# A change to a kernel

A Trainium2 kernel in Tile for eight cores. Each change is traced through the code before it is run; then its result is given, and at the end why.

## The inputs

From the reference program:

~~~python
kernel_name = 'mk_perceiver_d1_seqx_r4_8a0a61'
~~~

The reference program's inputs, by name, type and shape, before any split over the cores:

~~~text
x: bfloat16 [8, 64, 256]
ctx_1024: bfloat16 [8, 1024, 256]
L0_xattn_Wq: bfloat16 [256, 256]
L0_xattn_Wkv: bfloat16 [32, 256]
L0_xattn_Wc: bfloat16 [256, 256]
L0_attn_wq: bfloat16 [1024, 256]
L0_attn_wk: bfloat16 [1024, 256]
L0_attn_wv: bfloat16 [1024, 256]
L0_attn_wo: bfloat16 [256, 1024]
L0_ffn_rW1: bfloat16 [128, 256]
L0_ffn_rb1: bfloat16 [128]
L0_ffn_ln_g: bfloat16 [128]
L0_ffn_ln_b: bfloat16 [128]
L0_ffn_rW2: bfloat16 [8, 128]
L0_ffn_rb2: bfloat16 [8]
L0_ffn_qW: bfloat16 [8, 256, 256]
L0_ffn_qb: bfloat16 [8, 256]
L0_ffn_kW: bfloat16 [8, 256, 256]
L0_ffn_kb: bfloat16 [8, 256]
L0_ffn_vW: bfloat16 [8, 256, 256]
L0_ffn_vb: bfloat16 [8, 256]
L0_ffn_oW: bfloat16 [8, 256, 256]
L0_ffn_ob: bfloat16 [8, 256]
~~~

## The kernel

This version passes the check below.

~~~python
import numpy as np
import ml_dtypes
import concourse.bass as bass
from concourse import mybir
BF = mybir.dt.bfloat16
F32 = mybir.dt.float32
U16 = mybir.dt.uint16
U32 = mybir.dt.uint32
ACT = mybir.ActivationFunctionType
ALU = mybir.AluOpType
AX = mybir.AxisListType
ENG = mybir.EngineType
NEG = -1.0e30
def input_shard_spec():
    b = ("core_a", "core_b", "hbm")
    return {"x": (b, None, None), "ctx_1024": (b, None, None)}
def _consts():
    p = np.arange(128)[:, None]
    k = np.arange(64)
    two = np.arange(2)[None]
    c128 = np.concatenate([np.eye(128), (p // 32) % 2 == two, (p // 16) % 2 == two], axis=1)
    ind = np.zeros((8, 4, 128))
    for i in range(4):
        for a in range(2):
            ind[2 * i + a, i, 64 * a:64 * a + 64] = 1.0
    nm = np.where(k[None] > k[:, None], NEG, 0.0)
    tri = np.concatenate([nm, nm.T], axis=1)
    bf = lambda a: a.astype(ml_dtypes.bfloat16)
    return bf(c128), bf(ind.reshape(8, 512)), bf(tri)
def kernel(tc, ins, outs):
    nc = tc.nc
    out = outs[0]
    c128, cind, ctri = (nc.inline_tensor(a, name=f"kc{i}") for i, a in enumerate(_consts()))
    from contextlib import ExitStack
    with ExitStack() as st:
        wp = st.enter_context(tc.tile_pool(name="w", bufs=1))
        sp = st.enter_context(tc.tile_pool(name="s", bufs=2))
        pp = st.enter_context(tc.tile_pool(name="pp", bufs=2, space=bass.MemoryType.PSUM))
        p1 = st.enter_context(tc.tile_pool(name="p1", bufs=1, space=bass.MemoryType.PSUM))
        nc.scalar.preload_act_table_set("natural_log_exp_and_others")
        HF = (slice(0, 64), slice(64, 128))
        xd = wp.tile([64, 256], BF, name="xd")
        nc.sync.dma_start(out=xd[:], in_=ins["x"][0, :, :])
        cb = wp.tile([128, 132], BF, name="cb")
        nc.scalar.dma_start(out=cb[:], in_=c128[:, :])
        ident = cb[:, 0:128]
        def tload(name, src, rows, cols):
            t = wp.tile([128, cols // 128, rows], BF, name=name)
            nc.sync.dma_start_transpose(out=t[:], in_=src)
            return t
        WqT = tload("WqT", ins["L0_xattn_Wq"][:, :], 256, 256)
        ctxT = tload("ctxT", ins["ctx_1024"][0, :, :], 1024, 256)
        WkvT = tload("WkvT", ins["L0_xattn_Wkv"][:, :], 32, 256)
        WcT = tload("WcT", ins["L0_xattn_Wc"][:, :], 256, 256)
        wkT = tload("wkT", ins["L0_attn_wk"][:, :], 1024, 256)
        wqT = tload("wqT", ins["L0_attn_wq"][:, :], 1024, 256)
        wvT = tload("wvT", ins["L0_attn_wv"][:, :], 1024, 256)
        woT = tload("woT", ins["L0_attn_wo"][:, :], 256, 1024)
        rW1T = tload("rW1T", ins["L0_ffn_rW1"][:, :], 128, 256)
        eT = []
        for h in range(2):
            d = {}
            for n in ("q", "k", "v", "o"):
                d[n] = tload(f"{n}WT{h}", ins[f"L0_ffn_{n}W"][4 * h:4 * h + 4, :, :].rearrange("e o i -> (e o) i"), 1024, 256)
            for g in range(2):
                eT.append({n: t[:, :, 512 * g:512 * g + 512] for n, t in d.items()})
        dz = wp.tile([128, 128], BF, name="dz")
        nc.vector.memset(dz[:], 0.0)
        epst = wp.tile([128, 1], F32, name="epst")
        nc.vector.memset(epst[:], 1e-5)
        indr = wp.tile([128, 4, 128], BF, name="indr")
        nc.gpsimd.memset(indr[:], 0.0)
        Bt = wp.tile([128, 256], BF, name="Bt")
        nc.gpsimd.memset(Bt[:], 0.0)
        Ct = wp.tile([128, 128], BF, name="Ct")
        nc.gpsimd.memset(Ct[:], 0.0)
        iota = wp.tile([128, 512], U16, name="iota")
        nc.gpsimd.iota(iota[:], pattern=[[1, 512]], base=0, channel_multiplier=0)
        for rh in range(2):
            nc.gpsimd.dma_start(out=indr[64 * rh:64 * rh + 8].rearrange("p a b -> p (a b)"), in_=cind[:, :])
        identf = wp.tile([128, 128], F32, name="identf")
        nc.gpsimd.tensor_copy(identf[:], ident)
        nident = wp.tile([128, 128], BF, name="nident")
        nc.gpsimd.tensor_scalar(nident[:], ident, -1.0, None, op0=ALU.mult)
        maskq = wp.tile([128, 2, 64], BF, name="maskq")
        nc.gpsimd.tensor_copy(maskq[:], cb[:, 128:130].unsqueeze(2).to_broadcast([128, 2, 64]))
        mask2 = wp.tile([128, 2, 64], BF, name="mask2")
        nc.gpsimd.tensor_copy(mask2[:], cb[:, 130:132].unsqueeze(2).to_broadcast([128, 2, 64]))
        V2x = wp.tile([128, 2, 16], BF, name="V2x")
        nc.gpsimd.memset(V2x[:], 0.0)
        mpad = []
        for i in range(7):
            t = wp.tile([128, 128], BF, name=f"mpad{i}")
            nc.gpsimd.memset(t[:], 0.0)
            mpad.append(t)
        o32 = wp.tile([128, 32], BF, name="o32")
        nc.gpsimd.memset(o32[:], 0.0)
        for par in range(2):
            nc.gpsimd.memset(o32[HF[par], 16 * par:16 * par + 16], 1.0)
        ones = wp.tile([128, 128], BF, name="ones")
        nc.gpsimd.memset(ones[:], 1.0)
        identd = wp.tile([64, 2, 64], BF, name="identd")
        nc.gpsimd.tensor_copy(identd[:], cb[0:64, 0:64].unsqueeze(1).to_broadcast([64, 2, 64]))
        tri = wp.tile([64, 128], BF, name="tri")
        nc.gpsimd.dma_start(out=tri[:], in_=ctri[:, :])
        for i, n in enumerate(("qb", "kb", "vb", "ob")):
            nc.gpsimd.dma_start(out=Bt[8 * i:8 * i + 8, :], in_=ins[f"L0_ffn_{n}"][:, :])
        for i, n in enumerate(("rb1", "ln_g", "ln_b")):
            nc.gpsimd.dma_start(out=Ct[i:i + 1, :], in_=ins[f"L0_ffn_{n}"][None, :])
        nc.gpsimd.dma_start(out=Ct[3:4, 0:8], in_=ins["L0_ffn_rb2"][None, :])
        nc.gpsimd.dma_start(out=Ct[8:16, :], in_=ins["L0_ffn_rW2"][:, :])
        i8 = wp.tile([64, 8], F32, name="i8")
        nc.gpsimd.tensor_copy(i8[:], iota[0:64, 0:8])
        V2e = []
        for i in range(2):
            t = wp.tile([128, 2, 8, 2, 16], BF, name=f"V2e{i}")
            nc.gpsimd.memset(t[:], 0.0)
            V2e.append(t)
        acc = p1.tile([128, 512], F32, name="acc", tag="acc")
        xs = acc[0:64, 0:256]
        def psum(shape, dt=F32):
            return pp.tile(shape, dt, name="proj", tag="proj")
        def bank(shape, tag, dt=F32):
            return p1.tile(shape, dt, name=f"b{tag}", tag=tag)
        def mm(o, l, r, start=False):
            nc.tensor.matmul(o, l, r, start=start, stop=True, skip_group_check=True)
        def warm(n, start=False):
            for i in range(n):
                mm(acc[:, 256:384], dz[:], dz[:], start=start and i == 0)
        def layernorm(src, n, P):
            stt = sp.tile([P, 6], F32, name="bst")
            nc.vector.bn_stats(out=stt[:], in_=src)
            ag = sp.tile([P, 2], F32, name="bag")
            nc.vector.bn_aggr(out=ag[:], in_=stt[:])
            r = sp.tile([P, 1], F32, name="rstd")
            nc.scalar.activation(r[:], ag[:, 1:2], ACT.Ln, bias=epst[0:P, :])
            nc.scalar.activation(r[:], r[:], ACT.Exp, scale=-0.5)
            y = sp.tile([P, n], BF, name=f"ln{n}")
            nc.vector.tensor_scalar(y[:], src, ag[:, 0:1], r[:, 0:1], op0=ALU.subtract, op1=ALU.mult)
            return y
        def ln_T(src, name, fill):
            y = layernorm(src, 256, 64)
            warm(fill)
            ps = bank([128, 2, 64], "O")
            for c in range(2):
                mm(ps[:, c, :], y[:, c * 128:(c + 1) * 128], ident[0:64, 0:64], start=(c == 0))
            t = wp.tile([128, 2, 64], BF, name=name)
            nc.vector.tensor_copy(t[:], ps[:])
            return t
        def neg_T(mp, ps, eng=None):
            mm(ps, mp[:], nident[:], start=True)
            t = sp.tile([128, 128], BF, name="mT")
            if eng is None:
                nc.vector.tensor_copy(t[:], ps)
            else:
                nc.scalar.copy(t[:], ps)
            return t
        def rows_max(S, mp, n):
            nc.vector.tensor_reduce(mp[:].rearrange("p (b c) -> p b c", b=2)[:, :, 0:n],
                                    S[:, :, 0:64 * n].rearrange("p b (a k) -> p b a k", k=64), axis=AX.X, op=ALU.max)
        def recip(den, shape):
            l = sp.tile(shape, F32, name="lnden")
            nc.scalar.activation(l[:], den, ACT.Ln)
            r = sp.tile(shape, F32, name="rden")
            nc.scalar.activation(r[:], l[:], ACT.Exp, scale=-1.0)
            return r
        order = tc.manual_schedule(engines={ENG.PE})
        order.__enter__()
        warm(44, start=True)
        xT = ln_T(xd[:], "xT1", 0)
        mm(xs, ident[0:64, 0:64], xd[:], start=True)
        qp = psum([128, 2, 64])
        for c in range(2):
            for k in range(2):
                mm(qp[:, c, :], WqT[:, k, c * 128:(c + 1) * 128], xT[:, k, :], start=(c == 0 and k == 0))
        qpT = wp.tile([128, 2, 64], BF, name="qpT")
        nc.vector.tensor_copy(qpT[:], qp[:])
        warm(6)
        sc = bank([128, 2, 512], "A")
        for c in range(2):
            for h in range(2):
                mm(sc[HF[h], 0, :], qpT[:, c, :], ctxT[:, c, h * 512:(h + 1) * 512], start=(c == 0))
        mkv = bank([128, 8, 32], "B")
        for i in range(8):
            for c in range(2):
                mm(mkv[:, i, :], ctxT[:, c, i * 128:(i + 1) * 128], WkvT[:, c, :], start=(i == 0 and c == 0))
        Qx = wp.tile([128, 2, 2, 64], BF, name="Qx")
        nc.gpsimd.tensor_tensor(Qx[:], qpT[:].unsqueeze(2).to_broadcast([128, 2, 2, 64]),
                                maskq[:].unsqueeze(1).to_broadcast([128, 2, 2, 64]), op=ALU.mult)
        mkr = wp.tile([128, 8, 8, 16], BF, name="mkr")
        nc.scalar.copy(mkr[:], mkv[:, :, 0:16].unsqueeze(2).to_broadcast([128, 8, 8, 16]))
        mvs = wp.tile([128, 8, 16], BF, name="mvs")
        nc.scalar.copy(mvs[:], mkv[:, :, 16:32])
        mx8 = sp.tile([128, 8], F32, name="mx8")
        nc.vector.max(out=mx8[:], in_=sc[:, 0, :])
        ix8 = sp.tile([128, 8], U32, name="ix8")
        nc.vector.max_index(out=ix8[:], in_max=mx8[:], in_values=sc[:, 0, :])
        wps = psum([128, 2, 64])
        nc.tensor.transpose(wps[:].rearrange("p a b -> p (a b)"), mx8[:, 0:1].to_broadcast([128, 128]), identf[:])
        w1s = sp.tile([128, 64], F32, name="w1s")
        nc.scalar.copy(w1s[:], wps[:, 1, :])
        ixf = sp.tile([128, 1], F32, name="ixf")
        nc.vector.tensor_copy(ixf[:], ix8[:, 0:1])
        oh = wp.tile([128, 512], BF, name="oh")
        nc.vector.tensor_scalar(oh[:], iota[:], ixf[:, 0:1], None, op0=ALU.is_equal)
        win = wp.tile([128, 2, 64], BF, name="win")
        nc.vector.tensor_tensor(win[:, 0, :], wps[:, 0, :], w1s[:], op=ALU.is_ge)
        nc.vector.tensor_tensor(win[:, 1, :], wps[:, 0, :], w1s[:], op=ALU.is_lt)
        warm(14)
        ohp = bank([128, 4, 128], "O", BF)
        for i in range(4):
            nc.tensor.transpose(ohp[:, i, :], oh[:, i * 128:(i + 1) * 128], ident)
        ohT = wp.tile([128, 4, 128], BF, name="ohT")
        nc.vector.tensor_tensor(ohT[:], ohp[:], win[:].rearrange("p a b -> p (a b)").unsqueeze(1).to_broadcast([128, 4, 128]), op=ALU.mult)
        warm(6)
        mk = psum([128, 64])
        for i in range(8):
            mm(mk[:], mkr[:, i].rearrange("p a b -> p (a b)"), ohT[:, i % 4, HF[i // 4]], start=(i == 0))
        mv = psum([128, 16])
        for i in range(8):
            for par in range(2):
                mm(mv[HF[par], :], ohT[:, i % 4, HF[i // 4]], mvs[:, i, :], start=(i == 0))
        K2x = wp.tile([128, 2, 64], BF, name="K2x")
        nc.vector.tensor_tensor(K2x[:], mk[:].unsqueeze(1).to_broadcast([128, 2, 64]), mask2[:], op=ALU.mult)
        for par in range(2):
            nc.scalar.copy(V2x[HF[par], par, :], mv[HF[par], :])
        S = bank([128, 2, 512], "A")
        for c in range(2):
            for rh in range(2):
                mm(S[:, rh, c * 128:(c + 1) * 128], Qx[HF[rh], c], K2x[HF[rh]], start=(c == 0))
        rows_max(S, mpad[0], 4)
        ST = bank([128, 2, 512], "B")
        for rh in range(2):
            mm(ST[:, rh, 0:256], K2x[HF[rh]], Qx[HF[rh]], start=True)
        warm(8)
        mT = neg_T(mpad[0], S[:, 0, 0:128])
        warm(2)
        for c in range(2):
            for rh in range(2):
                mm(ST[:, rh, c * 128:(c + 1) * 128], indr[HF[rh], c], mT[HF[rh]])
        PT = sp.tile([128, 2, 2, 2, 64], BF, name="PTx")
        nc.scalar.activation(PT[:].rearrange("p r a b c -> p r (a b c)"), ST[:, :, 0:256], ACT.Exp, scale=0.25)
        Sa = bank([128, 2, 512], "A")
        identd_ = identd[:].rearrange("p a b -> p (a b)")
        for a in range(2):
            mm(Sa[:, a, 0:256], identd_, tri[:, 0:64].unsqueeze(1).to_broadcast([64, 4, 64]), start=True)
        warm(4)
        O = bank([128, 2, 256], "O")
        V2xf = V2x[:].rearrange("p a b -> p (a b)")
        for jj in range(4):
            mm(O[32 * jj:32 * jj + 32, 1, 0:128], o32[:], PT[:, jj // 2, :, jj % 2, :], start=True)
        for jj in range(4):
            mm(O[32 * jj:32 * jj + 32, 0, 0:128], V2xf, PT[:, jj // 2, :, jj % 2, :])
        R = recip(O[:, 1, 0:128], [128, 128])
        OTx = wp.tile([128, 2, 64], BF, name="OTx")
        nc.vector.tensor_tensor(OTx[:].rearrange("p a b -> p (a b)"), O[:, 0, 0:128], R[:], op=ALU.mult)
        STa = bank([128, 2, 512], "B")
        for a in range(2):
            mm(STa[:, a, 0:256], identd_, tri[:, 64:128].unsqueeze(1).to_broadcast([64, 4, 64]), start=True)
        warm(6)
        for c in range(2):
            mm(xs, OTx[:, c, :], WcT[:, c, :])
        warm(10)
        xT2 = ln_T(xs, "xT2", 10)
        warm(3)
        kq = []
        for W in (wkT, wqT):
            t = psum([128, 8, 64])
            for j in range(8):
                for k in range(2):
                    mm(t[:, j, :], W[:, k, j * 128:(j + 1) * 128], xT2[:, k, :], start=(j == 0 and k == 0))
            s = wp.tile([128, 8, 64], BF, name="kT" if W is wkT else "qT")
            nc.scalar.copy(s[:, 0:4, :], t[:, 0:4, :])
            nc.vector.tensor_copy(s[:, 4:8, :], t[:, 4:8, :])
            kq.append(s)
        KT, QT = kq
        va = bank([128, 512], "O")
        for k in range(2):
            wv = wvT[:, k, :].rearrange("p (j b a d) -> p j b a d", j=4, b=2, a=2)
            for jp in range(2):
                mm(va[HF[jp], :], xT2[:, k, :], wv[:, :, jp], start=(k == 0))
        for j in range(8):
            jp, jj = j % 2, j // 2
            for a in range(2):
                mm(Sa[HF[jp], a, jj * 64:(jj + 1) * 64], QT[HF[a], j, :], KT[HF[a], j, :])
        rows_max(Sa, mpad[1], 4)
        V2a = wp.tile([128, 4, 2, 64], BF, name="V2a")
        nc.scalar.copy(V2a[:].rearrange("p a b c -> p (a b c)"), va[:])
        for j in range(8):
            jp, jj = j % 2, j // 2
            for a in range(2):
                mm(STa[HF[jp], a, jj * 64:(jj + 1) * 64], KT[HF[a], j, :], QT[HF[a], j, :])
        warm(8)
        mTa = neg_T(mpad[1], Sa[:, 0, 0:128])
        warm(2)
        for jj in range(4):
            for jp in range(2):
                for a in range(2):
                    mm(STa[HF[jp], a, jj * 64:(jj + 1) * 64], ident[HF[a], 64 * a + jj:64 * a + jj + 1].to_broadcast([64, 64]),
                       mTa[HF[a], 64 * jp:64 * jp + 64])
        PTa = sp.tile([128, 2, 4, 64], BF, name="PTa")
        nc.scalar.activation(PTa[:].rearrange("p a b c -> p a (b c)"), STa[:, :, 0:256], ACT.Exp, scale=0.125)
        warm(8)
        Oa = bank([128, 2, 2, 256], "A")
        for a in range(2):
            for jp in range(2):
                mm(Oa[HF[a], jp, 1, :], ones[HF[jp], 0:64], PTa[HF[jp], a].rearrange("p b c -> p (b c)"), start=True)
        for jj in range(4):
            for a in range(2):
                for jp in range(2):
                    mm(Oa[HF[a], jp, 0, jj * 64:(jj + 1) * 64], V2a[HF[jp], jj, a, :], PTa[HF[jp], a, jj, :])
        la = sp.tile([128, 2, 256], F32, name="la")
        Ra = sp.tile([128, 2, 256], F32, name="Ra")
        for jp in range(2):
            nc.scalar.activation(la[:, jp, :], Oa[:, jp, 1, :], ACT.Ln)
        OTa = wp.tile([128, 2, 4, 64], BF, name="OTa")
        for jp in range(2):
            nc.scalar.activation(Ra[:, jp, :], la[:, jp, :], ACT.Exp, scale=-1.0)
            nc.vector.tensor_tensor(OTa[:, jp].rearrange("p b c -> p (b c)"), Oa[:, jp, 0, :], Ra[:, jp, :], op=ALU.mult)
        ctp = psum([128, 128], BF)
        nc.tensor.transpose(ctp[:], Ct[:], ident)
        CT = wp.tile([128, 128], BF, name="CT")
        nc.scalar.copy(CT[:], ctp[:])
        CTf = wp.tile([128, 2], F32, name="CTf")
        nc.scalar.copy(CTf[:], ctp[:, 1:3])
        warm(12)
        for jp in range(2):
            for jj in range(4):
                mm(xs, OTa[:, jp, jj, :], woT[:, 2 * jj + jp, :])
        warm(10)
        xT3 = ln_T(xs, "xT3", 10)
        G = wp.tile([128, 8, 64], F32, name="G")
        rt = bank([128, 512], "O")
        rr = {}
        def router1():
            hp = rt[0:64, 0:128]
            for k in range(2):
                mm(hp, xT3[:, k, :], rW1T[:, k, :], start=(k == 0))
            mm(hp, ident[:, 0:1].to_broadcast([128, 64]), Ct[:])
            rr["hs"] = layernorm(hp, 128, 64)
        def router2():
            mm(rt[:, 128:192], rr["hs"][:], ident[0:64, 0:64], start=True)
            hT = sp.tile([128, 64], BF, name="hT")
            nc.scalar.activation(hT[:], rt[:, 128:192], ACT.Relu, bias=CTf[:, 1:2], scale=CTf[:, 0:1])
            rr["hT"] = hT
        def router3():
            lp = rt[0:64, 192:200]
            mm(lp, rr["hT"][:], CT[:, 8:16], start=True)
            mm(lp, ident[:, 3:4].to_broadcast([128, 64]), Ct[:, 0:8])
            lg = sp.tile([64, 8], F32, name="lg")
            nc.vector.tensor_copy(lg[:], lp)
            l8 = sp.tile([64, 8], F32, name="l8")
            nc.vector.max(out=l8[:], in_=lg[:])
            li = sp.tile([64, 8], U32, name="li")
            nc.vector.max_index(out=li[:], in_max=l8[:], in_values=lg[:])
            lif = sp.tile([64, 8], F32, name="lif")
            nc.vector.tensor_copy(lif[:], li[:])
            dl = sp.tile([64, 1], F32, name="dl")
            nc.vector.tensor_tensor(dl[:], l8[:, 1:2], l8[:, 0:1], op=ALU.subtract)
            w12 = sp.tile([64, 2], F32, name="w12")
            e2 = sp.tile([64, 1], F32, name="e2")
            nc.scalar.activation(e2[:], dl[:], ACT.Exp)
            ed = sp.tile([64, 1], F32, name="ed")
            nc.vector.tensor_scalar(ed[:], e2[:], 1.0, None, op0=ALU.add)
            nc.vector.reciprocal(w12[:, 0:1], ed[:])
            nc.vector.tensor_tensor(w12[:, 1:2], e2[:], w12[:, 0:1], op=ALU.mult)
            ga = sp.tile([64, 8], F32, name="ga")
            nc.vector.tensor_scalar(ga[:], i8[:], lif[:, 0:1], w12[:, 0:1], op0=ALU.is_equal, op1=ALU.mult)
            gb = sp.tile([64, 8], F32, name="gb")
            nc.vector.tensor_scalar(gb[:], i8[:], lif[:, 1:2], w12[:, 1:2], op0=ALU.is_equal, op1=ALU.mult)
            gates = wp.tile([64, 8], BF, name="gates")
            nc.vector.tensor_tensor(gates[:], ga[:], gb[:], op=ALU.add)
            nc.vector.tensor_copy(mpad[6][0:64, 24:32], gates[:])
            GD = wp.tile([64, 8, 64], BF, name="GD")
            nc.vector.tensor_tensor(GD[:], ident[0:64, 0:64].unsqueeze(1).to_broadcast([64, 8, 64]),
                                    gates[:].unsqueeze(2).to_broadcast([64, 8, 64]), op=ALU.mult)
            rr["GD"] = GD
        def router4():
            mm(rt[:, 0:512], ones[0:64, :], rr["GD"][:], start=True)
            nc.scalar.copy(G[:].rearrange("p a b -> p (a b)"), rt[:])
        def outbias():
            gt = psum([128, 128])
            mm(gt[:], mpad[6][:], ident, start=True)
            gT = wp.tile([128, 64], BF, name="gT")
            nc.scalar.copy(gT[:], gt[:, 0:64])
            rr["gT"] = gT
        def outbias2():
            mm(xs, rr["gT"][:], Bt[:])
        P = [dict() for _ in range(4)]
        def projqk(g):
            W = eT[g]
            qk = psum([128, 2, 2, 2, 64])
            first = True
            for ty in range(2):
                for c in range(2):
                    r = ident[:, 8 * ty + 2 * g:8 * ty + 2 * g + 2].unsqueeze(2).to_broadcast([128, 2, 64])
                    mm(qk[:, ty, :, c, :], Bt[:, c * 128:(c + 1) * 128], r, start=first)
                    first = False
            for ty, n in enumerate("qk"):
                for e in range(2):
                    for c in range(2):
                        for k in range(2):
                            mm(qk[:, ty, e, c, :], W[n][:, k, e * 256 + c * 128:e * 256 + (c + 1) * 128], xT3[:, k, :])
            qks = sp.tile([128, 2, 4, 64], BF, name="qks")
            nc.scalar.copy(qks[:].rearrange("p a b c -> p (a b c)"), qk[:].rearrange("p a b c d -> p (a b c d)"))
            Q4 = sp.tile([128, 4, 2, 64], BF, name="Q4")
            nc.vector.tensor_tensor(Q4[:], qks[:, 0].unsqueeze(2).to_broadcast([128, 4, 2, 64]),
                                    maskq[:].unsqueeze(1).to_broadcast([128, 4, 2, 64]), op=ALU.mult)
            K2 = sp.tile([128, 4, 2, 64], BF, name="K2")
            eng = nc.vector if g == 0 else nc.gpsimd
            eng.tensor_tensor(K2[:], qks[:, 1].unsqueeze(2).to_broadcast([128, 4, 2, 64]),
                              mask2[:].unsqueeze(1).to_broadcast([128, 4, 2, 64]), op=ALU.mult)
            P[g].update(Q4=Q4, K2=K2)
        def projv(g):
            W = eT[g]
            v = psum([128, 2, 128])
            Bv = Bt[:].rearrange("p (j a d) -> p j a d", j=8, a=2)
            for e in range(2):
                idx = 16 + 2 * g + e
                wv = [W["v"][:, k, e * 256:(e + 1) * 256].rearrange("p (j a d) -> p j a d", j=8, a=2) for k in range(2)]
                for par in range(2):
                    mm(v[HF[par], e, :], ident[:, idx:idx + 1].to_broadcast([128, 64]), Bv[:, :, par, :], start=(e == 0))
                for k in range(2):
                    for par in range(2):
                        mm(v[HF[par], e, :], xT3[:, k, :], wv[k][:, :, par, :])
            V2 = V2e[g % 2]
            vv = v[:].rearrange("p e (j d) -> p e j d", j=8)
            nc.vector.tensor_copy(V2[HF[0], :, :, 0, :], vv[HF[0]])
            nc.scalar.copy(V2[HF[1], :, :, 1, :], vv[HF[1]])
            P[g]["V2"] = V2
        def scores(g):
            S = bank([128, 2, 512], "A")
            Q4, K2 = P[g]["Q4"], P[g]["K2"]
            for ec in range(4):
                for rh in range(2):
                    mm(S[:, rh, ec * 128:(ec + 1) * 128], Q4[HF[rh], ec], K2[HF[rh], ec], start=(ec == 0))
            rows_max(S, mpad[2 + g], 8)
            P[g]["S"] = S
        def scoresT(g):
            ST = bank([128, 2, 512], "B")
            Q4, K2 = P[g]["Q4"], P[g]["K2"]
            for ec in range(4):
                for rh in range(2):
                    mm(ST[:, rh, ec * 128:(ec + 1) * 128], K2[HF[rh], ec], Q4[HF[rh], ec], start=(ec == 0))
            P[g]["ST"] = ST
        def maxT(g):
            P[g]["mT"] = neg_T(mpad[2 + g], P[g]["S"][:, 0, 0:128], 1)
        def probs(g):
            ST, mT = P[g]["ST"], P[g]["mT"]
            for ec in range(4):
                for rh in range(2):
                    mm(ST[:, rh, ec * 128:(ec + 1) * 128], indr[HF[rh], ec], mT[HF[rh]])
            PT = sp.tile([128, 2, 4, 2, 64], BF, name="PT")
            nc.scalar.activation(PT[:].rearrange("p r a b c -> p (r a b c)"), ST[:].rearrange("p a b -> p (a b)"), ACT.Exp, scale=0.25)
            P[g]["PT"] = PT
        def pv(g):
            V2, PT = P[g]["V2"], P[g]["PT"]
            O = bank([128, 2, 256], "O")
            for jj in range(4):
                mm(O[32 * jj:32 * jj + 32, 1, :], o32[:], PT[:, jj // 2, :, jj % 2, :], start=True)
            for ec in range(4):
                for jj in range(4):
                    mm(O[32 * jj:32 * jj + 32, 0, ec * 64:(ec + 1) * 64],
                       V2[:, ec // 2, (ec % 2) * 4 + jj].rearrange("p a b -> p (a b)"), PT[:, jj // 2, ec, jj % 2, :])
            R = recip(O[:, 1, :], [128, 256])
            RG = sp.tile([128, 2, 2, 64], F32, name="RG")
            eng = nc.gpsimd if g < 3 else nc.vector
            eng.tensor_tensor(RG[:], R[:].rearrange("p (e c q) -> p e c q", e=2, c=2),
                              G[:, 2 * g:2 * g + 2, :].unsqueeze(2).to_broadcast([128, 2, 2, 64]), op=ALU.mult)
            OT = sp.tile([128, 4, 64], BF, name="OT")
            nc.vector.tensor_tensor(OT[:].rearrange("p a b -> p (a b)"), O[:, 0, :], RG[:].rearrange("p a b c -> p (a b c)"), op=ALU.mult)
            P[g]["OT"] = OT
        def outp(g):
            for ec in range(4):
                e, c = ec // 2, ec % 2
                mm(xs, P[g]["OT"][:, ec, :], eT[g]["o"][:, c, e * 256:(e + 1) * 256])
        projqk(0)
        projv(0)
        router1()
        projqk(1)
        scores(0)
        scoresT(0)
        projv(1)
        router2()
        router3()
        maxT(0)
        probs(0)
        scores(1)
        projqk(2)
        router4()
        scoresT(1)
        maxT(1)
        pv(0)
        probs(1)
        scores(2)
        projv(2)
        outbias()
        scoresT(2)
        outp(0)
        maxT(2)
        projqk(3)
        pv(1)
        probs(2)
        scores(3)
        projv(3)
        scoresT(3)
        outbias2()
        outp(1)
        maxT(3)
        pv(2)
        probs(3)
        outp(2)
        pv(3)
        outp(3)
        order.__exit__(None, None, None)
        mine = wp.tile([64, 256], BF, name="mine")
        nc.scalar.copy(mine[:, 0:128], xs[:, 0:128])
        nc.vector.tensor_copy(mine[:, 128:256], xs[:, 128:256])
        every = wp.tile([64, 8, 256], BF, name="every")
        with tc.collective(replica_groups=[list(range(8))], shared_outs=[every[:]], sems=1) as cc:
            (recv,) = cc.sems
            cc.remote_dma_broadcast_einops(every[:], mine[:], remote_sem=recv, repeat="R p f -> S p R f")
            cc.wait_inc(recv, 16, acquire=[every[:]])
        nc.sync.dma_start(out=out[:, :, :].rearrange("r p f -> p r f"), in_=every[:])
~~~

## The check

Each version is built for the chip and then run in the instruction-level simulator with its race detector on. The run must end, and the outputs must be finite and agree with the reference within bounds. A version can fail by a data race, a semaphore race, a deadlock, NaN or inf, wrong values, a read of memory that it has not written, or a refusal by the build. The simulator fills memory that was never written with NaN and refuses most reads of bytes that still belong to an earlier tile. Tile gives a tile its slot at its first write; tiles of one tag take their slots in the order in which the code first writes them, while other ready work may be reordered; a deadlock over slots is found when the kernel is built. The race detector takes semaphore waits and drains, with what follows from them, as order. Queue order serves between TensorE's matmuls and transposes, except in the row-tile case below; on another engine it does not order a compute instruction's write after an earlier compute instruction's read, whatever the distance. It also counts as data races, when nothing orders them, two engines on one PSUM bank and 32-partition quadrant, reads included; two matmuls from different row tiles of one tiling mode into one bank and quadrant; and two Pool instructions in which different Q7 cores both read or both write the same 16 partitions, the cores being counted from each operand's start partition. A wait on an engine's compute instruction covers its earlier compute instructions. Most reads of SBUF or PSUM bytes last written under another tensor's name are refused, padding included.

## Change 1, to the kernel above

~~~diff
--- before.py
+++ after.py
@@ -18,7 +18,7 @@
     p = np.arange(128)[:, None]
     k = np.arange(64)
     two = np.arange(2)[None]
-    c128 = np.concatenate([np.eye(128), (p // 32) % 2 == two, (p // 16) % 2 == two], axis=1)
+    c128 = np.concatenate([(p // 32) % 2 == two, (p // 16) % 2 == two], axis=1)
     ind = np.zeros((8, 4, 128))
     for i in range(4):
         for a in range(2):
@@ -41,19 +41,16 @@
         HF = (slice(0, 64), slice(64, 128))
         xd = wp.tile([64, 256], BF, name="xd")
         nc.sync.dma_start(out=xd[:], in_=ins["x"][0, :, :])
-        cb = wp.tile([128, 132], BF, name="cb")
-        nc.scalar.dma_start(out=cb[:], in_=c128[:, :])
-        ident = cb[:, 0:128]
-        def tload(name, src, rows, cols):
+        def tload(name, src, rows, cols, eng=nc.sync):
             t = wp.tile([128, cols // 128, rows], BF, name=name)
-            nc.sync.dma_start_transpose(out=t[:], in_=src)
+            eng.dma_start_transpose(out=t[:], in_=src)
             return t
-        WqT = tload("WqT", ins["L0_xattn_Wq"][:, :], 256, 256)
         ctxT = tload("ctxT", ins["ctx_1024"][0, :, :], 1024, 256)
+        WqT = tload("WqT", ins["L0_xattn_Wq"][:, :], 256, 256, nc.scalar)
         WkvT = tload("WkvT", ins["L0_xattn_Wkv"][:, :], 32, 256)
         WcT = tload("WcT", ins["L0_xattn_Wc"][:, :], 256, 256)
+        wqT = tload("wqT", ins["L0_attn_wq"][:, :], 1024, 256)
         wkT = tload("wkT", ins["L0_attn_wk"][:, :], 1024, 256)
-        wqT = tload("wqT", ins["L0_attn_wq"][:, :], 1024, 256)
         wvT = tload("wvT", ins["L0_attn_wv"][:, :], 1024, 256)
         woT = tload("woT", ins["L0_attn_wo"][:, :], 256, 1024)
         rW1T = tload("rW1T", ins["L0_ffn_rW1"][:, :], 128, 256)
@@ -68,24 +65,31 @@
         nc.vector.memset(dz[:], 0.0)
         epst = wp.tile([128, 1], F32, name="epst")
         nc.vector.memset(epst[:], 1e-5)
+        identt = wp.tile([128, 128], BF, name="ident")
+        nc.gpsimd.memset(identt[:], 1.0)
+        nc.gpsimd.affine_select(identt[:], identt[:], pattern=[[-1, 128]], compare_op=ALU.is_equal, fill=0.0,
+                                base=0, channel_multiplier=1)
+        ident = identt[:]
+        cb = wp.tile([128, 4], BF, name="cb")
+        nc.gpsimd.dma_start(out=cb[:], in_=c128[:, :])
         indr = wp.tile([128, 4, 128], BF, name="indr")
         nc.gpsimd.memset(indr[:], 0.0)
+        for rh in range(2):
+            nc.gpsimd.dma_start(out=indr[64 * rh:64 * rh + 8].rearrange("p a b -> p (a b)"), in_=cind[:, :])
+        iota = wp.tile([128, 512], U16, name="iota")
+        nc.gpsimd.iota(iota[:], pattern=[[1, 512]], base=0, channel_multiplier=0)
+        identf = wp.tile([128, 128], F32, name="identf")
+        nc.gpsimd.tensor_copy(identf[:], ident)
+        maskq = wp.tile([128, 2, 64], BF, name="maskq")
+        nc.gpsimd.tensor_copy(maskq[:], cb[:, 0:2].unsqueeze(2).to_broadcast([128, 2, 64]))
+        mask2 = wp.tile([128, 2, 64], BF, name="mask2")
+        nc.gpsimd.tensor_copy(mask2[:], cb[:, 2:4].unsqueeze(2).to_broadcast([128, 2, 64]))
+        nident = wp.tile([128, 128], BF, name="nident")
+        nc.gpsimd.tensor_scalar(nident[:], ident, -1.0, None, op0=ALU.mult)
         Bt = wp.tile([128, 256], BF, name="Bt")
         nc.gpsimd.memset(Bt[:], 0.0)
         Ct = wp.tile([128, 128], BF, name="Ct")
         nc.gpsimd.memset(Ct[:], 0.0)
-        iota = wp.tile([128, 512], U16, name="iota")
-        nc.gpsimd.iota(iota[:], pattern=[[1, 512]], base=0, channel_multiplier=0)
-        for rh in range(2):
-            nc.gpsimd.dma_start(out=indr[64 * rh:64 * rh + 8].rearrange("p a b -> p (a b)"), in_=cind[:, :])
-        identf = wp.tile([128, 128], F32, name="identf")
-        nc.gpsimd.tensor_copy(identf[:], ident)
-        nident = wp.tile([128, 128], BF, name="nident")
-        nc.gpsimd.tensor_scalar(nident[:], ident, -1.0, None, op0=ALU.mult)
-        maskq = wp.tile([128, 2, 64], BF, name="maskq")
-        nc.gpsimd.tensor_copy(maskq[:], cb[:, 128:130].unsqueeze(2).to_broadcast([128, 2, 64]))
-        mask2 = wp.tile([128, 2, 64], BF, name="mask2")
-        nc.gpsimd.tensor_copy(mask2[:], cb[:, 130:132].unsqueeze(2).to_broadcast([128, 2, 64]))
         V2x = wp.tile([128, 2, 16], BF, name="V2x")
         nc.gpsimd.memset(V2x[:], 0.0)
         mpad = []
@@ -100,7 +104,7 @@
         ones = wp.tile([128, 128], BF, name="ones")
         nc.gpsimd.memset(ones[:], 1.0)
         identd = wp.tile([64, 2, 64], BF, name="identd")
-        nc.gpsimd.tensor_copy(identd[:], cb[0:64, 0:64].unsqueeze(1).to_broadcast([64, 2, 64]))
+        nc.gpsimd.tensor_copy(identd[:], identt[0:64, 0:64].unsqueeze(1).to_broadcast([64, 2, 64]))
         tri = wp.tile([64, 128], BF, name="tri")
         nc.gpsimd.dma_start(out=tri[:], in_=ctri[:, :])
         for i, n in enumerate(("qb", "kb", "vb", "ob")):
@@ -124,9 +128,9 @@
             return p1.tile(shape, dt, name=f"b{tag}", tag=tag)
         def mm(o, l, r, start=False):
             nc.tensor.matmul(o, l, r, start=start, stop=True, skip_group_check=True)
-        def warm(n, start=False):
+        def fill(n, dst):
             for i in range(n):
-                mm(acc[:, 256:384], dz[:], dz[:], start=start and i == 0)
+                mm(dst, dz[:], dz[:], start=True)
         def layernorm(src, n, P):
             stt = sp.tile([P, 6], F32, name="bst")
             nc.vector.bn_stats(out=stt[:], in_=src)
@@ -138,9 +142,9 @@
             y = sp.tile([P, n], BF, name=f"ln{n}")
             nc.vector.tensor_scalar(y[:], src, ag[:, 0:1], r[:, 0:1], op0=ALU.subtract, op1=ALU.mult)
             return y
-        def ln_T(src, name, fill):
+        def ln_T(src, name, n=0, dst=None):
             y = layernorm(src, 256, 64)
-            warm(fill)
+            fill(n, dst)
             ps = bank([128, 2, 64], "O")
             for c in range(2):
                 mm(ps[:, c, :], y[:, c * 128:(c + 1) * 128], ident[0:64, 0:64], start=(c == 0))
@@ -166,17 +170,22 @@
             return r
         order = tc.manual_schedule(engines={ENG.PE})
         order.__enter__()
-        warm(44, start=True)
-        xT = ln_T(xd[:], "xT1", 0)
+        mm(acc[:, 256:384], dz[:], dz[:], start=True)
+        qp = psum([128, 2, 64])
+        qpf = qp[:].rearrange("p a b -> p (a b)")
+        xT = ln_T(xd[:], "xT1", 29, qpf)
         mm(xs, ident[0:64, 0:64], xd[:], start=True)
-        qp = psum([128, 2, 64])
+        fill(6, qpf)
         for c in range(2):
             for k in range(2):
                 mm(qp[:, c, :], WqT[:, k, c * 128:(c + 1) * 128], xT[:, k, :], start=(c == 0 and k == 0))
         qpT = wp.tile([128, 2, 64], BF, name="qpT")
         nc.vector.tensor_copy(qpT[:], qp[:])
-        warm(6)
+        Qx = wp.tile([128, 2, 2, 64], BF, name="Qx")
+        nc.vector.tensor_tensor(Qx[:], qpT[:].unsqueeze(2).to_broadcast([128, 2, 2, 64]),
+                                maskq[:].unsqueeze(1).to_broadcast([128, 2, 2, 64]), op=ALU.mult)
         sc = bank([128, 2, 512], "A")
+        fill(4, sc[:, 0, 0:128])
         for c in range(2):
             for h in range(2):
                 mm(sc[HF[h], 0, :], qpT[:, c, :], ctxT[:, c, h * 512:(h + 1) * 512], start=(c == 0))
@@ -184,9 +193,6 @@
         for i in range(8):
             for c in range(2):
                 mm(mkv[:, i, :], ctxT[:, c, i * 128:(i + 1) * 128], WkvT[:, c, :], start=(i == 0 and c == 0))
-        Qx = wp.tile([128, 2, 2, 64], BF, name="Qx")
-        nc.gpsimd.tensor_tensor(Qx[:], qpT[:].unsqueeze(2).to_broadcast([128, 2, 2, 64]),
-                                maskq[:].unsqueeze(1).to_broadcast([128, 2, 2, 64]), op=ALU.mult)
         mkr = wp.tile([128, 8, 8, 16], BF, name="mkr")
         nc.scalar.copy(mkr[:], mkv[:, :, 0:16].unsqueeze(2).to_broadcast([128, 8, 8, 16]))
         mvs = wp.tile([128, 8, 16], BF, name="mvs")
@@ -196,6 +202,7 @@
         ix8 = sp.tile([128, 8], U32, name="ix8")
         nc.vector.max_index(out=ix8[:], in_max=mx8[:], in_values=sc[:, 0, :])
         wps = psum([128, 2, 64])
+        fill(6, wps[:].rearrange("p a b -> p (a b)"))
         nc.tensor.transpose(wps[:].rearrange("p a b -> p (a b)"), mx8[:, 0:1].to_broadcast([128, 128]), identf[:])
         w1s = sp.tile([128, 64], F32, name="w1s")
         nc.scalar.copy(w1s[:], wps[:, 1, :])
@@ -206,22 +213,22 @@
         win = wp.tile([128, 2, 64], BF, name="win")
         nc.vector.tensor_tensor(win[:, 0, :], wps[:, 0, :], w1s[:], op=ALU.is_ge)
         nc.vector.tensor_tensor(win[:, 1, :], wps[:, 0, :], w1s[:], op=ALU.is_lt)
-        warm(14)
+        mk = psum([128, 128])
+        fill(10, mk[:])
         ohp = bank([128, 4, 128], "O", BF)
         for i in range(4):
             nc.tensor.transpose(ohp[:, i, :], oh[:, i * 128:(i + 1) * 128], ident)
         ohT = wp.tile([128, 4, 128], BF, name="ohT")
         nc.vector.tensor_tensor(ohT[:], ohp[:], win[:].rearrange("p a b -> p (a b)").unsqueeze(1).to_broadcast([128, 4, 128]), op=ALU.mult)
-        warm(6)
-        mk = psum([128, 64])
+        fill(7, mk[:])
         for i in range(8):
-            mm(mk[:], mkr[:, i].rearrange("p a b -> p (a b)"), ohT[:, i % 4, HF[i // 4]], start=(i == 0))
+            mm(mk[:, 0:64], mkr[:, i].rearrange("p a b -> p (a b)"), ohT[:, i % 4, HF[i // 4]], start=(i == 0))
         mv = psum([128, 16])
         for i in range(8):
             for par in range(2):
                 mm(mv[HF[par], :], ohT[:, i % 4, HF[i // 4]], mvs[:, i, :], start=(i == 0))
         K2x = wp.tile([128, 2, 64], BF, name="K2x")
-        nc.vector.tensor_tensor(K2x[:], mk[:].unsqueeze(1).to_broadcast([128, 2, 64]), mask2[:], op=ALU.mult)
+        nc.vector.tensor_tensor(K2x[:], mk[:, 0:64].unsqueeze(1).to_broadcast([128, 2, 64]), mask2[:], op=ALU.mult)
         for par in range(2):
             nc.scalar.copy(V2x[HF[par], par, :], mv[HF[par], :])
         S = bank([128, 2, 512], "A")
@@ -232,9 +239,10 @@
         ST = bank([128, 2, 512], "B")
         for rh in range(2):
             mm(ST[:, rh, 0:256], K2x[HF[rh]], Qx[HF[rh]], start=True)
-        warm(8)
+        O = bank([128, 2, 256], "O")
+        fill(9, O[:, 0, 0:128])
         mT = neg_T(mpad[0], S[:, 0, 0:128])
-        warm(2)
+        fill(4, O[:, 0, 0:128])
         for c in range(2):
             for rh in range(2):
                 mm(ST[:, rh, c * 128:(c + 1) * 128], indr[HF[rh], c], mT[HF[rh]])
@@ -244,8 +252,7 @@
         identd_ = identd[:].rearrange("p a b -> p (a b)")
         for a in range(2):
             mm(Sa[:, a, 0:256], identd_, tri[:, 0:64].unsqueeze(1).to_broadcast([64, 4, 64]), start=True)
-        warm(4)
-        O = bank([128, 2, 256], "O")
+        fill(6, O[:, 0, 0:128])
         V2xf = V2x[:].rearrange("p a b -> p (a b)")
         for jj in range(4):
             mm(O[32 * jj:32 * jj + 32, 1, 0:128], o32[:], PT[:, jj // 2, :, jj % 2, :], start=True)
@@ -257,23 +264,26 @@
         STa = bank([128, 2, 512], "B")
         for a in range(2):
             mm(STa[:, a, 0:256], identd_, tri[:, 64:128].unsqueeze(1).to_broadcast([64, 4, 64]), start=True)
-        warm(6)
+        tq = psum([128, 8, 64])
+        tqf = tq[:, 0:2, :].rearrange("p a b -> p (a b)")
+        fill(11, tqf)
         for c in range(2):
             mm(xs, OTx[:, c, :], WcT[:, c, :])
-        warm(10)
-        xT2 = ln_T(xs, "xT2", 10)
-        warm(3)
+        xT2 = ln_T(xs, "xT2", 26, tqf)
+        fill(4, tqf)
         kq = []
-        for W in (wkT, wqT):
-            t = psum([128, 8, 64])
+        for W in (wqT, wkT):
+            t = tq if W is wqT else psum([128, 8, 64])
             for j in range(8):
                 for k in range(2):
                     mm(t[:, j, :], W[:, k, j * 128:(j + 1) * 128], xT2[:, k, :], start=(j == 0 and k == 0))
             s = wp.tile([128, 8, 64], BF, name="kT" if W is wkT else "qT")
-            nc.scalar.copy(s[:, 0:4, :], t[:, 0:4, :])
-            nc.vector.tensor_copy(s[:, 4:8, :], t[:, 4:8, :])
+            if W is wqT:
+                nc.vector.tensor_copy(s[:], t[:])
+            else:
+                nc.scalar.copy(s[:], t[:])
             kq.append(s)
-        KT, QT = kq
+        QT, KT = kq
         va = bank([128, 512], "O")
         for k in range(2):
             wv = wvT[:, k, :].rearrange("p (j b a d) -> p j b a d", j=4, b=2, a=2)
@@ -290,9 +300,10 @@
             jp, jj = j % 2, j // 2
             for a in range(2):
                 mm(STa[HF[jp], a, jj * 64:(jj + 1) * 64], KT[HF[a], j, :], QT[HF[a], j, :])
-        warm(8)
+        w = psum([128, 128])
+        fill(9, w[:])
         mTa = neg_T(mpad[1], Sa[:, 0, 0:128])
-        warm(2)
+        fill(5, w[:])
         for jj in range(4):
             for jp in range(2):
                 for a in range(2):
@@ -300,7 +311,7 @@
                        mTa[HF[a], 64 * jp:64 * jp + 64])
         PTa = sp.tile([128, 2, 4, 64], BF, name="PTa")
         nc.scalar.activation(PTa[:].rearrange("p a b c -> p a (b c)"), STa[:, :, 0:256], ACT.Exp, scale=0.125)
-        warm(8)
+        fill(8, w[:])
         Oa = bank([128, 2, 2, 256], "A")
         for a in range(2):
             for jp in range(2):
@@ -323,29 +334,40 @@
         nc.scalar.copy(CT[:], ctp[:])
         CTf = wp.tile([128, 2], F32, name="CTf")
         nc.scalar.copy(CTf[:], ctp[:, 1:3])
-        warm(12)
+        fill(14, w[:])
         for jp in range(2):
             for jj in range(4):
                 mm(xs, OTa[:, jp, jj, :], woT[:, 2 * jj + jp, :])
-        warm(10)
-        xT3 = ln_T(xs, "xT3", 10)
+        def projbias(g):
+            qk = psum([128, 2, 2, 2, 64])
+            first = True
+            for ty in range(2):
+                for c in range(2):
+                    r = ident[:, 8 * ty + 2 * g:8 * ty + 2 * g + 2].unsqueeze(2).to_broadcast([128, 2, 64])
+                    mm(qk[:, ty, :, c, :], Bt[:, c * 128:(c + 1) * 128], r, start=first)
+                    first = False
+            P[g]["qk"] = qk
+        P = [dict() for _ in range(4)]
+        projbias(0)
+        fill(20, w[:])
+        xT3 = ln_T(xs, "xT3")
+        fill(3, w[:])
         G = wp.tile([128, 8, 64], F32, name="G")
-        rt = bank([128, 512], "O")
         rr = {}
         def router1():
-            hp = rt[0:64, 0:128]
+            hp = acc[0:64, 256:384]
             for k in range(2):
-                mm(hp, xT3[:, k, :], rW1T[:, k, :], start=(k == 0))
+                mm(hp, xT3[:, k, :], rW1T[:, k, :])
             mm(hp, ident[:, 0:1].to_broadcast([128, 64]), Ct[:])
             rr["hs"] = layernorm(hp, 128, 64)
         def router2():
-            mm(rt[:, 128:192], rr["hs"][:], ident[0:64, 0:64], start=True)
+            mm(acc[:, 384:448], rr["hs"][:], ident[0:64, 0:64])
             hT = sp.tile([128, 64], BF, name="hT")
-            nc.scalar.activation(hT[:], rt[:, 128:192], ACT.Relu, bias=CTf[:, 1:2], scale=CTf[:, 0:1])
+            nc.scalar.activation(hT[:], acc[:, 384:448], ACT.Relu, bias=CTf[:, 1:2], scale=CTf[:, 0:1])
             rr["hT"] = hT
         def router3():
-            lp = rt[0:64, 192:200]
-            mm(lp, rr["hT"][:], CT[:, 8:16], start=True)
+            lp = acc[0:64, 448:456]
+            mm(lp, rr["hT"][:], CT[:, 8:16])
             mm(lp, ident[:, 3:4].to_broadcast([128, 64]), Ct[:, 0:8])
             lg = sp.tile([64, 8], F32, name="lg")
             nc.vector.tensor_copy(lg[:], lp)
@@ -376,8 +398,9 @@
                                     gates[:].unsqueeze(2).to_broadcast([64, 8, 64]), op=ALU.mult)
             rr["GD"] = GD
         def router4():
-            mm(rt[:, 0:512], ones[0:64, :], rr["GD"][:], start=True)
-            nc.scalar.copy(G[:].rearrange("p a b -> p (a b)"), rt[:])
+            Gp = psum([128, 8, 64])
+            mm(Gp[:], ones[0:64, :], rr["GD"][:], start=True)
+            nc.scalar.copy(G[:], Gp[:])
         def outbias():
             gt = psum([128, 128])
             mm(gt[:], mpad[6][:], ident, start=True)
@@ -386,23 +409,24 @@
             rr["gT"] = gT
         def outbias2():
             mm(xs, rr["gT"][:], Bt[:])
-        P = [dict() for _ in range(4)]
         def projqk(g):
             W = eT[g]
-            qk = psum([128, 2, 2, 2, 64])
-            first = True
-            for ty in range(2):
-                for c in range(2):
-                    r = ident[:, 8 * ty + 2 * g:8 * ty + 2 * g + 2].unsqueeze(2).to_broadcast([128, 2, 64])
-                    mm(qk[:, ty, :, c, :], Bt[:, c * 128:(c + 1) * 128], r, start=first)
-                    first = False
+            if g:
+                projbias(g)
+            qk = P[g]["qk"]
             for ty, n in enumerate("qk"):
                 for e in range(2):
                     for c in range(2):
                         for k in range(2):
                             mm(qk[:, ty, e, c, :], W[n][:, k, e * 256 + c * 128:e * 256 + (c + 1) * 128], xT3[:, k, :])
             qks = sp.tile([128, 2, 4, 64], BF, name="qks")
-            nc.scalar.copy(qks[:].rearrange("p a b c -> p (a b c)"), qk[:].rearrange("p a b c d -> p (a b c d)"))
+            qkf = qk[:].rearrange("p a b c d -> p a (b c d)")
+            qksf = qks[:].rearrange("p a b c -> p a (b c)")
+            if g:
+                nc.scalar.copy(qksf, qkf)
+            else:
+                for ty in range(2):
+                    nc.scalar.copy(qksf[:, ty], qkf[:, ty])
             Q4 = sp.tile([128, 4, 2, 64], BF, name="Q4")
             nc.vector.tensor_tensor(Q4[:], qks[:, 0].unsqueeze(2).to_broadcast([128, 4, 2, 64]),
                                     maskq[:].unsqueeze(1).to_broadcast([128, 4, 2, 64]), op=ALU.mult)
@@ -425,8 +449,8 @@
                         mm(v[HF[par], e, :], xT3[:, k, :], wv[k][:, :, par, :])
             V2 = V2e[g % 2]
             vv = v[:].rearrange("p e (j d) -> p e j d", j=8)
-            nc.vector.tensor_copy(V2[HF[0], :, :, 0, :], vv[HF[0]])
-            nc.scalar.copy(V2[HF[1], :, :, 1, :], vv[HF[1]])
+            for par in range(2):
+                nc.vector.tensor_copy(V2[HF[par], :, :, par, :], vv[HF[par]])
             P[g]["V2"] = V2
         def scores(g):
             S = bank([128, 2, 512], "A")
@@ -462,6 +486,9 @@
                 for jj in range(4):
                     mm(O[32 * jj:32 * jj + 32, 0, ec * 64:(ec + 1) * 64],
                        V2[:, ec // 2, (ec % 2) * 4 + jj].rearrange("p a b -> p (a b)"), PT[:, jj // 2, ec, jj % 2, :])
+            P[g]["O"] = O
+        def post(g):
+            O = P[g]["O"]
             R = recip(O[:, 1, :], [128, 256])
             RG = sp.tile([128, 2, 2, 64], F32, name="RG")
             eng = nc.gpsimd if g < 3 else nc.vector
@@ -474,48 +501,51 @@
             for ec in range(4):
                 e, c = ec // 2, ec % 2
                 mm(xs, P[g]["OT"][:, ec, :], eT[g]["o"][:, c, e * 256:(e + 1) * 256])
+        router1()
         projqk(0)
         projv(0)
-        router1()
         projqk(1)
+        router2()
         scores(0)
         scoresT(0)
+        router3()
         projv(1)
-        router2()
-        router3()
         maxT(0)
         probs(0)
         scores(1)
         projqk(2)
+        scoresT(1)
+        pv(0)
         router4()
-        scoresT(1)
+        post(0)
         maxT(1)
-        pv(0)
         probs(1)
         scores(2)
         projv(2)
+        scoresT(2)
+        pv(1)
+        post(1)
+        projqk(3)
         outbias()
-        scoresT(2)
         outp(0)
         maxT(2)
-        projqk(3)
-        pv(1)
         probs(2)
         scores(3)
         projv(3)
+        outbias2()
         scoresT(3)
-        outbias2()
+        pv(2)
+        post(2)
         outp(1)
         maxT(3)
-        pv(2)
         probs(3)
+        pv(3)
+        post(3)
         outp(2)
-        pv(3)
         outp(3)
         order.__exit__(None, None, None)
         mine = wp.tile([64, 256], BF, name="mine")
-        nc.scalar.copy(mine[:, 0:128], xs[:, 0:128])
-        nc.vector.tensor_copy(mine[:, 128:256], xs[:, 128:256])
+        nc.scalar.copy(mine[:], xs)
         every = wp.tile([64, 8, 256], BF, name="every")
         with tc.collective(replica_groups=[list(range(8))], shared_outs=[every[:]], sems=1) as cc:
             (recv,) = cc.sems
~~~

### Trace

1. The hunks in order.
 - `c128` loses its identity columns and becomes [128,4].
 - Loads: `WqT` moves to the ACT queue, `ctxT` goes first, and `wqT`/`wkT` swap.
 - `identt` is made on Pool by memset and `affine_select`; `cb` is loaded by a Pool DMA; the Pool set-up is reordered.
 - `warm` on `acc` becomes `fill(n, dst)`, with start=True on `qp`, `sc`, `wps`, `mk`, `O`, `tq` and a new proj tile `w`.
 - `mk` grows to [128,128]. `Qx` moves to DVE. Q is projected before K.
 - `projbias(0)` is hoisted. The router leaves tag O for `acc` columns 256:456, without start. `Gp` becomes a proj tile.
 - `qks` for g=0 is copied in two parts; both `V2` copies are on DVE.
 - `pv` is split into `pv` and `post`; the phase order changes; `mine` is one ACT copy.

2. Constants. `(p // 32) % 2 == two` is [128,2] bool, so two of them give [128,4], cast to bf16 as 0/1. `cb[:, 0:2]` feeds `maskq` and `cb[:, 2:4]` feeds `mask2`, the former columns 128:130 and 130:132. The bytes of `cb` come from its own DMA, issued on Pool before the copies that read them; Tile places the wait.

3. Is `ident` really the identity? After `memset(identt, 1.0)`, the select value at (p,k) is `0 + 1*p - k`. With `is_equal`, p=0,k=0 keeps 1; p=0,k=1 gives -1 and is filled with 0; p=127,k=127 keeps 1. It works in place in SBUF, so Pool may use it. Memset and select both start at partition 0, so each core sees its own 16 partitions. `identf`, `nident` and `identd` all follow the select and read `identt`.

4. Do two transposing streams overlap? `WqT` is issued from ACT between SP transposes. The Trainium skill's DMA page says such streams corrupt each other unless the later waits for the earlier one's full count. Tile serialises transposes on different streams, so the wait is emitted. These waits follow Tile's scheduled order, each for a transpose scheduled earlier: no cycle.

5. The accumulate bits of `acc`. The first `mm(acc[:, 256:384], dz, dz, start=True)` writes 128 partitions, clearing bits of the whole 2 KiB bank in all four quadrants, then setting columns 256:384. `mm(xs, ..., xd, start=True)` covers partitions 0:64 and clears the whole bank in quadrants 0 and 1, then sets columns 0:256. No later `acc` matmul has start.
 - `hp`, partitions 0:64, columns 256:384: bits clear, so k=0 overwrites; k=1 and the bias add.
 - `acc[:, 384:448]`: quadrants 0-1 were cleared by `xs`, quadrants 2-3 by the first matmul, and nothing wrote there since. It overwrites.
 - `lp`, columns 448:456: clear; the first overwrites, the second adds.
 The PSUM page's rule of whole bank times written quadrants is what this rests on. The `xs` partial sum keeps its bits, since nobody starts again.

6. Can an engine meet PE in the `acc` bank? DVE reads `hp` and `lp`, ACT reads 384:448, while PE later adds to `xs` there. All are one tile, and Tile serialises same-bank pairs of two engines within a tensor. PE-to-PE writes are in queue order; `router2` has K=64 from row 0 and its neighbours K=128, so no two row tiles of one mode meet.

7. Do the fills leave residue? `qp`: 35 zero writes, then c=0,k=0 starts and clears the bank. `sc`: zeros in the first 128 columns of bank 0, then both halves start at c=0. `wps`: zeros before the transpose, so adding or overwriting gives the same value. `mk`: the loop starts at i=0 on all 128 partitions; readers take only 0:64. `O`: [128,2,256] fp32 is one bank; each `O[32jj..., 1, 0:128]` start clears its quadrant, so the later `O[..., 0, 0:128]` overwrites. `tq`: j=0,k=0 starts over 128 partitions. `w` is never read. `projbias` starts once, covers all eight 64-column parts, and the products add.

8. Proj slots (two), in first-write order: `qp`(0), `wps`(1), `mk`(0 after `qpT`), `mv`(1 after `win`), `tq`(0 after `K2x`), K's `t`(1), `w`(0 after Q's copy), `ctp`(1 after K's copy), `qk0`(1). Does `qk0` wait on something behind it? `w` stays live to `fill(3, w)`, but `ctp` is freed by the `CT` and `CTf` copies, which need only the transpose. Then `v0`(0, after that fill), `qk1`, `v1`, `qk2`, `Gp`, `v2`, `qk3`, `gt`, `v3`, each drained by copies that need nothing later from PE.

9. Tag O: `ps`, `ohp`, `O`, `ps`, `va`, `ps`, then pv(0). pv(1) needs post(0)'s reads; post(0) needs `G`, from `router4`, placed before post(0) and before pv(1) on PE. pv(2) follows post(1), pv(3) follows post(2). So the PE order never reaches a writer whose release lies behind it. Tag A: scores(1) follows maxT(0), scores(2) maxT(1), scores(3) maxT(2). Tag B: scoresT(1), (2), (3) follow probs(0), (1), (2).

10. SBUF rings of two. `Q4`/`K2` for g=2 come after scoresT(0), for g=3 after scoresT(1). `PT2` follows pv(1) and `PT3` pv(2). `OT2` in post(2) needs outp(0), which is earlier; `OT3` needs outp(1), also earlier. `V2e[0]` is rewritten by projv(2) after pv(0), `V2e[1]` by projv(3) after pv(1).

11. Names and shapes. `QT, KT = kq` matches the order (wqT, wkT). `P` exists before `projbias(0)`. `fill(0, None)` in `xT3` loops zero times. `Gp` and `GD` are both 8 by 64 per partition, N=512, one bank. `qksf[:, ty]` and `qkf[:, ty]` are [128,256]. `Qx` on DVE has both inputs starting at partition 0. The `V2` halves keep partition halves on both sides, and only DVE now reads `v`.

12. Forecast. No fault follows from the steps. The riskiest new access is the start-less router group in `acc`; it is closed by `mm(xs, ident[0:64, 0:64], xd[:], start=True)` together with the first matmul on all quadrants. A smaller doubt is the select's comparison operand, on which the Trainium skill does not say. The version is expected to pass.

Verdict before the run: it passes the check (chance of passing: 83 in 100).

### Result

The version passed the check.

## Why change 1 passed

A near version read memory that it had not written, or went out of bounds:

~~~text
concourse.bass_interp.WorkerFailure: Worker process crashed during simulation: 1 (exit code 1), 2 (exit code 1), 3 (exit code 1), 4 (exit code 1), 5 (exit code 1), 6 (exit code 1), 7 (exit code 1), 8 (exit code 1)
Worker 1 raised RuntimeError: Attempt to read data for sbuf tensor G_716 (id: 93) accessed memory that's uninitialized
(The other workers' errors are in this exception's `raised`, and on stderr.)
~~~

From that version to this one:

~~~diff
--- before.py
+++ after.py
@@ -487,4 +487,7 @@
                     mm(O[32 * jj:32 * jj + 32, 0, ec * 64:(ec + 1) * 64],
                        V2[:, ec // 2, (ec % 2) * 4 + jj].rearrange("p a b -> p (a b)"), PT[:, jj // 2, ec, jj % 2, :])
+            P[g]["O"] = O
+        def post(g):
+            O = P[g]["O"]
             R = recip(O[:, 1, :], [128, 256])
             RG = sp.tile([128, 2, 2, 64], F32, name="RG")
@@ -515,4 +518,5 @@
         pv(0)
         router4()
+        post(0)
         maxT(1)
         probs(1)
@@ -521,4 +525,5 @@
         scoresT(2)
         pv(1)
+        post(1)
         projqk(3)
         outbias()
@@ -531,8 +536,10 @@
         scoresT(3)
         pv(2)
+        post(2)
         outp(1)
         maxT(3)
         probs(3)
         pv(3)
+        post(3)
         outp(2)
         outp(3)
~~~

The easiest place to break was the gate tile `G`. It is written only in `router4`, by `nc.scalar.copy(G[:], Gp[:])`, and read when `RG` is formed from `G[:, 2 * g:2 * g + 2, :]`. The change moves `router4()` behind `pv(0)`. Before the change it stood ahead of `pv(0)`, whose body also held the `RG` multiply, so the write was coded before the read.

The change keeps that order by ending `pv` at `P[g]["O"] = O` and putting the reciprocal, `RG` and `OT` in `post(g)`, called as `pv(0)`, `router4()`, `post(0)`. Tile derives a wait from earlier accesses in the code, so the read of `G` in `post(0)` depends on the copy.

The near version lacks exactly this split: its `pv(0)` still computes `RG`, with `router4()` following. The read of `G` then has no earlier write to depend on, and the run stops with "sbuf tensor G_716 ... accessed memory that's uninitialized".

The router's start-less matmuls in `acc` also hold: the first matmul clears all four quadrants of the bank, and `mm(xs, ident[0:64, 0:64], xd[:], start=True)` clears the lower two again.

On a chip. No chip run of this version is shown, and a pass in the simulator leaves that open.

The trace in hindsight. The forecast was right. Step 9 holds the deciding fact: "post(0) needs `G`, from `router4`, placed before post(0)". It used this for slot order in tag O and did not name the unwritten read it prevents; step 12 ranked the `acc` group as riskiest instead.

Step 4 holds: each such wait is for a transpose scheduled earlier, so ACT's transpose closes no cycle. Recounted, steps 5, 7, 8 and 10 stand: 29 + 6 = 35 fills on `qp`, and the proj slots fall as listed, with `qk0` following `ctp` in slot 1 because `w` still holds slot 0.

The result settles the doubt about the comparison operand of `affine_select`, for the simulator only.

To carry over. When a producer call is moved behind a stage in a Tile kernel, check that every read of its tile still comes later in code order, including reads in the elementwise tail of a function named for its matmuls.
